# A change to a kernel

A Trainium2 kernel in raw Bass. Each change is traced through the code before it is run; then its result is given, and at the end why.

## The kernel

This version passes the check below.

~~~python
from contextlib import ExitStack
import concourse.bass as bass
from concourse import mybir
F32 = mybir.dt.float32
I32 = mybir.dt.int32
ALU = mybir.AluOpType
ACT = mybir.ActivationFunctionType
P = 128
Q = 32
F = 27
D = 128
PACK = P // Q
HF = (F - 1) // 2
SLOTS = HF + 1
NC = (SLOTS + PACK - 1) // PACK
SPARE = Q - F
R = 125
MAXC = 10
SCALARS = (2, 5, 7)
HOT = 8
EARLY = (0, 0, 2, 2, 2, 1, 1, 2)
def bottom_places():
    places, first = [], 0
    used = SLOTS % PACK
    if used:
        places.append((0, Q * (PACK - used), Q * used, NC - 1))
        first = Q * (PACK - used)
    for k in range(SLOTS):
        count = min(SPARE, D - first)
        if count > 0:
            places.append((first, count, Q * (k % PACK) + F, k // PACK))
            first += count
    assert first == D
    return places
def build_tower(nc, bottom, ids, ids_hot, tables, gathered, hot, w_bottom, w_inter, b1, w2, b2, w3, ident_in, hot_row_in, mask_in, out):
    B = bottom.shape[0]
    T = B // P
    N1 = w_inter.shape[2]
    M1 = N1 // P
    N2 = w2.shape[2]
    M2 = N2 // P
    G = len(gathered)
    H = len(hot)
    GROUPS = [list(range(f, min(f + 4, G))) for f in range(0, G, 4)]
    NG = len(GROUPS)
    NROWS = 3
    NTAB = 4
    HALF = Q // 2
    chunks = [tables[f].shape[0] // R for f in hot]
    WT = max(chunks) * D
    before = [sum(chunks[:n]) for n in range(H + 1)]
    NOV, NOS = 6, 4
    NDIST = 2
    by_vector = [(n, c) for n in range(H) for c in range(chunks[n]) if c % 8 not in SCALARS]
    by_scalar = [(n, c) for n in range(H) for c in range(chunks[n]) if c % 8 in SCALARS]
    def chunk_number(made, j):
        n, c = made[j]
        return before[n] + c
    def made_before(made, n, c=0):
        return sum(m < (n, c) for m in made)
    F32R = mybir.dt.float32r
    with ExitStack() as ctx:
        def sb(name, shape, dt=F32):
            return ctx.enter_context(nc.sbuf_tensor(name, shape, dt))
        def ps(name, shape):
            return ctx.enter_context(nc.psum_tensor(name, shape, F32))
        def sem(name):
            return ctx.enter_context(nc.semaphore(name))
        ids_sb = sb("ids_sb", [P, T, F], I32)
        rows = sb("rows", [P, NROWS, G, D])
        xt = sb("xt", [D, T, P, F])
        bot = sb("bot", [P, T, D])
        bot_t = sb("bot_t", [D, T, P])
        ident = sb("ident", [P, P])
        wb = sb("wb", [P, 2, N1])
        wbs = sb("wbs", [P, N1])
        wi = sb("wi", [P, NC, N1])
        w2_sb = sb("w2_sb", [P, M1, N2])
        w3_sb = sb("w3_sb", [P, M2])
        b1_sb = sb("b1_sb", [P, M1])
        b2_sb = sb("b2_sb", [P, M2])
        z = sb("z", [P, NC, T, P])
        h1 = sb("h1", [P, 2, M1, P])
        h2 = sb("h2", [P, 2, M2, P])
        y_sb = sb("y_sb", [1, B])
        mask = sb("mask", [P, NC], I32)
        hot_row = sb("hot_row", [P, 2, 2, MAXC])
        ids_i = sb("ids_i", [H, B], I32)
        ids_r = sb("ids_r", [H, B], F32R)
        spread = sb("spread", [H, H, P], F32R)
        tab = sb("tab", [R, NTAB, WT])
        tab_hi = sb("tab_hi", [R, 3, WT], F32R)
        tab_lo = sb("tab_lo", [R, 3, WT], F32R)
        onehot_v = sb("onehot_v", [R, NOV, B], F32R)
        onehot_s = sb("onehot_s", [R, NOS, B], F32R)
        distance = sb("distance", [R, NDIST, B])
        NTP = 2
        HM = M1 // 2
        tp = [ps(f"tp{k}", [P, 4, P]) for k in range(NTP)]
        gram = ps("gram", [P, Q, Q])
        h1_bank = [ps(f"h1_bank{k}", [P, 512]) for k in range(2)]
        h1_ps = [h1_bank[k][:, 0:HM * P].rearrange("p (m b) -> p m b", m=HM) for k in range(2)]
        h2_ps = ps("h2_ps", [P, 512])
        y_ps = ps("y_ps", [P, 512])
        ids_ps_v = [h2_ps, y_ps]
        ids_ps_s = [gram[:, k * HALF:(k + 1) * HALF, :].rearrange("p q c -> p (q c)") for k in range(2)]
        hot_ps = h1_bank
        last_h2_ps = [h2_ps[:, 0:P], tp[0][:, 0, :]]
        ids_in = sem("ids_in")
        ident_in_s = sem("ident_in")
        bot_in = sem("bot_in")
        wb_in = sem("wb_in")
        wi_in = sem("wi_in")
        w2_in = sem("w2_in")
        small_in = sem("small_in")
        row_in = [[sem(f"row_in{t}_{g}") for g in range(NG)] for t in range(T)]
        ids_hot_in = sem("ids_hot_in")
        hot_row_in_s = sem("hot_row_in_s")
        mask_in_s = sem("mask_in_s")
        tab_in = [sem(f"tab_in{k}") for k in range(NTAB)]
        ids_cast = sem("ids_cast")
        ids_v_spread = sem("ids_v_spread")
        ids_s_spread = sem("ids_s_spread")
        hi_ready = sem("hi_ready")
        lo_ready = sem("lo_ready")
        onehot_v_ready = sem("onehot_v_ready")
        onehot_s_ready = sem("onehot_s_ready")
        distance_ready = sem("distance_ready")
        onehot_used = sem("onehot_used")
        hot_copied = sem("hot_copied")
        turned = sem("turned")
        tp_copied_v = sem("tp_copied_v")
        tp_copied_s = sem("tp_copied_s")
        wbs_ready = sem("wbs_ready")
        wbs_placed = sem("wbs_placed")
        bottom_placed = sem("bottom_placed")
        z_zeroed = sem("z_zeroed")
        gram_ready = sem("gram_ready")
        far_columns = sem("far_columns")
        packed = sem("packed")
        h1_done = sem("h1_done")
        h1_v_ready = sem("h1_v_ready")
        h1_s_ready = sem("h1_s_ready")
        h2_done = sem("h2_done")
        h2_ready = sem("h2_ready")
        y_done = sem("y_done")
        y_ready = sem("y_ready")
        last_h2_done = sem("last_h2_done")
        last_h2_ready = [sem(f"last_h2_ready{m}") for m in range(M2)]
        out_done = sem("out_done")
        def bank(t, g):
            return 1 + t * NG + g
        early_before = [sum(EARLY[:n]) for n in range(H + 1)]
        EARLY_BANKS = early_before[H]
        def early(n):
            return range(early_before[n], early_before[n + 1])
        def copied_by(n):
            return (tp_copied_v, n // 2 + 1) if n % 2 == 0 else (tp_copied_s, (n + 1) // 2)
        def evacuate(copy, eng, n):
            eng.wait_ge(turned, n + 1)
            if n == 0:
                return copy(bot_t[:, :, :], tp[0][:, 0:T, :])
            t, g = (n - 1) // NG, (n - 1) % NG
            fs = GROUPS[g]
            src = tp[n % NTP][:, 0:len(fs), :].rearrange("d f b -> d b f")
            return copy(xt[:, t, :, fs[0]:fs[-1] + 1], src)
        def pack_operands(t, s, g, first):
            n = len(range(g, SLOTS, PACK))
            src = gram[Q * s:Q * s + F, :, first + g:first + g + PACK * (n - 1) + 1:PACK].rearrange("i q c -> i c q")
            return z[Q * g:Q * g + F, 0:n, t, Q * s:Q * s + Q], src, n
        block = ctx.enter_context(nc.Block())
        @block.sync
        def _(sp):
            sp.dma_start(ids_sb[:, :, :], ids.rearrange("(t p) f -> p t f", p=P)).then_inc(ids_in, 16)
            def load_table(n):
                src = tables[hot[n]].rearrange("(p c) d -> p (c d)", c=chunks[n])
                for p0, p1 in ((0, R // 16 * 16), (R // 16 * 16, R)):
                    sp.dma_start(tab[p0:p1, n % NTAB, 0:chunks[n] * D], src[p0:p1, :]).then_inc(tab_in[n % NTAB], 16)
            sp.dma_start(ids_i[:, :], ids_hot).then_inc(ids_hot_in, 16)
            sp.dma_start(ident[:, :], ident_in).then_inc(ident_in_s, 16)
            load_table(0)
            sp.dma_start(hot_row[:, :, :, :], hot_row_in).then_inc(hot_row_in_s, 16)
            for n in range(1, min(NTAB, H)):
                load_table(n)
            sp.dma_start(bot[:, :, :], bottom.rearrange("(t p) d -> p t d", p=P)).then_inc(bot_in, 16)
            sp.dma_start(wb[:, :, :], w_bottom).then_inc(wb_in, 16)
            for n in range(NTAB, H):
                sp.wait_ge(hi_ready, n - NTAB + 1)
                sp.wait_ge(lo_ready, n - NTAB + 1)
                load_table(n)
            sp.dma_start(wi[:, :, :], w_inter).then_inc(wi_in, 16)
            sp.dma_start(mask[:, :], mask_in).then_inc(mask_in_s, 16)
            sp.wait_ge(z_zeroed, 1)
            sp.wait_ge(*copied_by(0))
            for row, count, p, c in bottom_places():
                sp.dma_start(z[p:p + count, c, :, :], bot_t[row:row + count, :, :]).then_inc(bottom_placed, 16)
            sp.wait_ge(wi_in, 16)
            sp.wait_ge(wbs_ready, 1)
            for row, count, p, c in bottom_places():
                sp.dma_start(wi[p:p + count, c, :], wbs[row:row + count, :]).then_inc(wbs_placed, 16)
            sp.dma_start(b1_sb[:, :], b1).then_inc(small_in, 16)
            sp.dma_start(b2_sb[:, :], b2).then_inc(small_in, 16)
            sp.dma_start(w3_sb[:, :], w3).then_inc(small_in, 16)
            sp.dma_start(w2_sb[:, :, :], w2).then_inc(w2_in, 16)
            sp.wait_ge(y_ready, T)
            sp.dma_start(out.rearrange("b o -> o b"), y_sb[:, :]).then_inc(out_done, 16)
            sp.wait_ge(out_done, 16)
        @block.gpsimd
        def _(pool):
            pool.wait_ge(ids_in, 16)
            for t in range(T):
                for g, fs in enumerate(GROUPS):
                    if t >= NROWS:
                        pool.wait_ge(turned, bank(t - NROWS, g) + 1)
                    for k in fs:
                        f = gathered[k]
                        pool.indirect_dma_start(
                            rows[:, t % NROWS, k, :], None, tables[f],
                            bass.IndirectOffsetOnAxis(ap=ids_sb[:, t, f:f + 1], axis=0),
                        ).then_inc(row_in[t][g], 16)
        @block.tensor
        def _(pe):
            def spread_ids(n):
                if n == 0:
                    pe.wait_ge(ids_cast, 2)
                if n >= 2:
                    pe.wait_ge(onehot_v_ready, made_before(by_vector, n - 1))
                    pe.wait_ge(onehot_s_ready, made_before(by_scalar, n - 1))
                pe.matmul(ids_ps_v[n % 2][0:R, :], spread[:, n, 0:R], ids_r[:, :], start=True,
                          stop=True).then_inc(ids_v_spread, 1)
                pe.matmul(ids_ps_s[n % 2][0:R, :], spread[:, n, 0:R], ids_r[:, :],
                          start=True,
                          stop=True).then_inc(ids_s_spread, 1)
            def turn_bank(n):
                if n >= NTP:
                    pe.wait_ge(*copied_by(n - NTP))
                if n == 0:
                    pe.wait_ge(ident_in_s, 16)
                    pe.wait_ge(bot_in, 16)
                    sources = [bot[:, t, :] for t in range(T)]
                else:
                    t, g = (n - 1) // NG, (n - 1) % NG
                    pe.wait_ge(row_in[t][g], 16 * len(GROUPS[g]))
                    sources = [rows[:, t % NROWS, f, :] for f in GROUPS[g]]
                for k, source in enumerate(sources):
                    last = pe.transpose(tp[n % NTP][:, k, :], source, ident[:, :])
                last.then_inc(turned, 1)
            for n in range(min(2, H)):
                spread_ids(n)
            for n in range(H):
                pe.wait_ge(hi_ready, n + 1)
                if n >= 2:
                    pe.wait_ge(hot_copied, n - 1)
                for c in range(chunks[n]):
                    if (n, c) in by_vector:
                        j = by_vector.index((n, c))
                        pe.wait_ge(onehot_v_ready, j + 1)
                        onehot = onehot_v[:, j % NOV, :]
                    else:
                        j = by_scalar.index((n, c))
                        pe.wait_ge(onehot_s_ready, j + 1)
                        onehot = onehot_s[:, j % NOS, :]
                    cols = slice(c * D, (c + 1) * D)
                    pe.matmul(hot_ps[n % 2][:, :], tab_hi[:, n % 3, cols], onehot, start=(c == 0), stop=False)
                    if c == 0:
                        pe.wait_ge(lo_ready, n + 1)
                    pe.matmul(hot_ps[n % 2][:, :], tab_lo[:, n % 3, cols], onehot,
                              start=False, stop=(c == chunks[n] - 1)).then_inc(onehot_used, 1)
                    for k, b in enumerate(early(n)):
                        if c == 2 + 3 * k:
                            turn_bank(b)
                if n + 2 < H:
                    spread_ids(n + 2)
            def turn(t, groups):
                for g in groups:
                    if bank(t, g) >= EARLY_BANKS:
                        turn_bank(bank(t, g))
            def grams(t):
                pe.wait_ge(*copied_by(bank(t, NG - 1)))
                pe.wait_ge(*copied_by(bank(t, NG - 2)))
                if t == 0:
                    pe.wait_ge(hot_copied, H)
                    pe.wait_ge(onehot_s_ready, len(by_scalar))
                if t >= 1:
                    pe.wait_ge(packed, PACK * t)
                for pair in (range(0, PACK // 2), range(PACK // 2, PACK)):
                    for q in range(Q):
                        for s in pair:
                            x = xt[:, t, Q * s + q, :]
                            last = pe.matmul(gram[Q * s:Q * s + F, q, 0:F], x, x, start=True, stop=True)
                    last.then_inc(gram_ready, 1)
            def layer1(t, m):
                if m == 0:
                    if t == 0:
                        pe.wait_ge(wbs_placed, 16 * len(bottom_places()))
                        pe.wait_ge(bottom_placed, 16 * len(bottom_places()))
                    pe.wait_ge(packed, PACK * (t + 1))
                if t >= 1 and m % HM == 0:
                    pe.wait_ge(h1_s_ready if m == 0 else h1_v_ready, t)
                psum, cols = h1_ps[m // HM][:, m % HM, :], slice(m * P, (m + 1) * P)
                for c in range(NC):
                    last = pe.matmul(psum, wi[:, c, cols], z[:, c, t, :], start=(c == 0), stop=(c == NC - 1))
                if m % HM == HM - 1:
                    last.then_inc(h1_done, 1)
            def layer2(t):
                if t == 0:
                    pe.wait_ge(w2_in, 16)
                pe.wait_ge(h1_s_ready, t + 1)
                pe.wait_ge(h1_v_ready, t + 1)
                if t == 0:
                    pe.wait_ge(onehot_v_ready, len(by_vector))
                if t >= 1:
                    pe.wait_ge(h2_ready, t)
                for m in range(M2):
                    for c in range(M1):
                        last = pe.matmul(h2_ps[:, m * P:(m + 1) * P], w2_sb[:, c, m * P:(m + 1) * P],
                                         h1[:, t % 2, c, :], start=(c == 0), stop=(c == M1 - 1))
                last.then_inc(h2_done, 1)
            def layer3(t):
                if t == 0:
                    pe.wait_ge(small_in, 48)
                pe.wait_ge(h2_ready, t + 1)
                if t >= 1:
                    pe.wait_ge(y_ready, t)
                for m in range(M2):
                    last = pe.matmul(y_ps[0:1, 0:P], w3_sb[:, m:m + 1], h2[:, t % 2, m, :],
                                     start=(m == 0), stop=(m == M2 - 1))
                last.then_inc(y_done, 1)
            for t in range(T):
                turn(t, [0, 1])
                if t >= 1:
                    layer1(t - 1, 0)
                turn(t, [2])
                if t >= 1:
                    layer1(t - 1, 1)
                turn(t, [3])
                if t >= 1:
                    for m in range(HM, M1):
                        layer1(t - 1, m)
                if t >= 2:
                    layer3(t - 2)
                turn(t, range(4, NG))
                grams(t)
                if t >= 1:
                    layer2(t - 1)
            layer3(T - 2)
            t = T - 1
            for m in range(M1):
                layer1(t, m)
            pe.wait_ge(h2_ready, t)
            for c in range(M1):
                if c % HM == 0:
                    pe.wait_ge(h1_s_ready if c == 0 else h1_v_ready, T)
                for m in range(M2):
                    last = pe.matmul(last_h2_ps[m], w2_sb[:, c, m * P:(m + 1) * P], h1[:, t % 2, c, :],
                                     start=(c == 0), stop=(c == M1 - 1))
                    if c == M1 - 1:
                        last.then_inc(last_h2_done, 1)
            pe.wait_ge(y_ready, t)
            for m in range(M2):
                pe.wait_ge(last_h2_ready[m], 1)
                last = pe.matmul(y_ps[0:1, 0:P], w3_sb[:, m:m + 1], h2[:, t % 2, m, :],
                                 start=(m == 0), stop=(m == M2 - 1))
            last.then_inc(y_done, 1)
        @block.vector
        def _(dve):
            dve.wait_ge(ids_hot_in, 16)
            dve.tensor_copy(ids_r[:, :], ids_i[:, :]).then_inc(ids_cast, 1)
            dve.memset(z[0:Q * (SLOTS % PACK), NC - 1, :, :], 0.0).then_inc(z_zeroed, 1)
            def split_low(n):
                dve.wait_ge(hi_ready, n + 1)
                if n >= 3:
                    dve.wait_ge(onehot_used, before[n - 2])
                w = chunks[n] * D
                dve.tensor_tensor(tab_lo[:, n % 3, 0:w], tab[:, n % NTAB, 0:w], tab_hi[:, n % 3, 0:w].bitcast(F32),
                                  ALU.subtract).then_inc(lo_ready, 1)
            def move_banks(banks):
                for n in banks:
                    if n % 2 == 0:
                        evacuate(dve.tensor_copy, dve, n).then_inc(tp_copied_v, 1)
            dve.wait_ge(hot_row_in_s, 16)
            for n in range(H):
                dve.wait_ge(ids_v_spread, n + 1)
                for c in range(chunks[n]):
                    if n == 0 and c == 1:
                        split_low(0)
                    if n + 1 < H and c == chunks[n] // 2:
                        split_low(n + 1)
                    if (n, c) not in by_vector:
                        continue
                    j = by_vector.index((n, c))
                    if j >= NOV:
                        dve.wait_ge(onehot_used, chunk_number(by_vector, j - NOV) + 1)
                    dve.tensor_scalar(onehot_v[:, j % NOV, :], ids_ps_v[n % 2][0:R, :],
                                      hot_row[0:R, 0, int(chunks[n] != MAXC), c:c + 1], None,
                                      ALU.is_equal).then_inc(onehot_v_ready, 1)
                move_banks(early(n))
                if n == H - 3:
                    dve.wait_ge(wb_in, 16)
                    dve.tensor_tensor(wbs[:, :], wb[:, 0, :], wb[:, 1, :], ALU.add).then_inc(wbs_ready, 1)
            def move(t, groups):
                move_banks([bank(t, g) for g in groups if bank(t, g) >= EARLY_BANKS])
            def near_columns(t):
                if t == 0:
                    dve.wait_ge(mask_in_s, 16)
                for s in range(PACK):
                    dve.wait_ge(far_columns, PACK * t + s + 1)
                    for g in range(PACK):
                        cells, columns, n = pack_operands(t, s, g, 0)
                        where = mask[Q * g:Q * g + F, 0:n].unsqueeze(2).broadcast_to([F, n, Q])
                        last = dve.copy_predicated(cells, where, columns)
                    last.then_inc(packed, 1)
            def hidden1(t):
                if t == 0:
                    dve.wait_ge(small_in, 48)
                dve.wait_ge(h1_done, 2 * t + 2)
                if t >= 2:
                    dve.wait_ge(h2_done, t - 1)
                for k in range(HM):
                    last = dve.tensor_scalar(h1[:, t % 2, HM + k, :], h1_ps[1][:, k, :], b1_sb[:, HM + k:HM + k + 1],
                                             0.0, ALU.add, ALU.max)
                last.then_inc(h1_v_ready, 1)
            def hidden2(t):
                dve.wait_ge(h2_done, t + 1)
                if t >= 2:
                    dve.wait_ge(y_done, t - 1)
                for m in range(M2):
                    last = dve.tensor_scalar(h2[:, t % 2, m, :], h2_ps[:, m * P:(m + 1) * P],
                                             b2_sb[:, m:m + 1], 0.0, ALU.add, ALU.max)
                last.then_inc(h2_ready, 1)
            def output(t):
                dve.wait_ge(y_done, t + 1)
                dve.tensor_copy(y_sb[0:1, t * P:(t + 1) * P], y_ps[0:1, 0:P]).then_inc(y_ready, 1)
            for t in range(T):
                move(t, [0, 1, 2, 3])
                if t >= 1:
                    hidden1(t - 1)
                if t >= 2:
                    output(t - 2)
                move(t, range(4, NG))
                near_columns(t)
                if t >= 1:
                    hidden2(t - 1)
            output(T - 2)
            hidden1(T - 1)
            dve.wait_ge(last_h2_done, 2)
            dve.wait_ge(y_done, T - 2)
            dve.tensor_scalar(h2[:, (T - 1) % 2, 1, :], last_h2_ps[1], b2_sb[:, 1:2], 0.0,
                              ALU.add, ALU.max).then_inc(last_h2_ready[1], 1)
            output(T - 1)
        @block.scalar
        def _(act):
            def split_high(n):
                act.wait_ge(tab_in[n % NTAB], 32 * (n // NTAB + 1))
                if n >= 3:
                    act.wait_ge(onehot_used, before[n - 2])
                w = chunks[n] * D
                act.copy(tab_hi[:, n % 3, 0:w], tab[:, n % NTAB, 0:w]).then_inc(hi_ready, 1)
            act.wait_ge(ident_in_s, 16)
            act.copy(spread[:, :, :], ident[0:H, 0:H].unsqueeze(2).broadcast_to([H, H, P])).then_inc(ids_cast, 1)
            def onehots(n):
                if n == 0:
                    act.wait_ge(hot_row_in_s, 16)
                act.wait_ge(ids_s_spread, n + 1)
                of_table = range(made_before(by_scalar, n), made_before(by_scalar, n + 1))
                for some in [of_table[k:k + 2] for k in range(0, len(of_table), 2)]:
                    for j in some:
                        c = by_scalar[j][1]
                        if j >= NDIST:
                            act.wait_ge(onehot_s_ready, j - NDIST + 1)
                        act.activation(distance[:, j % NDIST, :], ids_ps_s[n % 2][0:R, :], ACT.Abs,
                                       bias=hot_row[0:R, 1, int(chunks[n] != MAXC), c:c + 1]).then_inc(distance_ready, 1)
                    for j in some:
                        act.wait_ge(distance_ready, j + 1)
                        if j >= NOS:
                            act.wait_ge(onehot_used, chunk_number(by_scalar, j - NOS) + 1)
                        act.activation(onehot_s[:, j % NOS, :], distance[:, j % NDIST, :], ACT.Relu,
                                       bias=1.0, scale=-1.0).then_inc(onehot_s_ready, 1)
            def move_banks(banks):
                for n in banks:
                    if n % 2 == 1:
                        evacuate(act.copy, act, n).then_inc(tp_copied_s, 1)
            for n in range(min(2, H)):
                split_high(n)
            onehots(0)
            for n in range(H):
                if n + 1 < H:
                    onehots(n + 1)
                if n + 2 < H:
                    split_high(n + 2)
                move_banks(early(n))
                act.wait_ge(onehot_used, before[n + 1])
                act.copy(xt[:, :, :, G + n], hot_ps[n % 2][:, :].rearrange("d (t b) -> d t b", t=T)).then_inc(hot_copied, 1)
            def move(t, groups):
                move_banks([bank(t, g) for g in groups if bank(t, g) >= EARLY_BANKS])
            def all_far_columns(t):
                if t == 0:
                    act.wait_ge(z_zeroed, 1)
                for s in range(PACK):
                    act.wait_ge(gram_ready, 2 * t + s // (PACK // 2) + 1)
                    for g in range(PACK):
                        cells, columns, _ = pack_operands(t, s, g, HF)
                        last = act.copy(cells, columns)
                    last.then_inc(far_columns, 1)
            def hidden1(t):
                if t == 0:
                    act.wait_ge(small_in, 48)
                act.wait_ge(h1_done, 2 * t + 1)
                if t >= 2:
                    act.wait_ge(h2_done, t - 1)
                for k in range(HM):
                    last = act.activation(h1[:, t % 2, k, :], h1_ps[0][:, k, :], ACT.Relu, bias=b1_sb[:, k:k + 1])
                last.then_inc(h1_s_ready, 1)
            for t in range(T):
                move(t, [0, 1, 2])
                if t >= 1:
                    hidden1(t - 1)
                move(t, range(3, NG))
                all_far_columns(t)
            hidden1(T - 1)
            act.wait_ge(last_h2_done, 1)
            act.wait_ge(y_done, T - 2)
            act.activation(h2[:, (T - 1) % 2, 0, :], last_h2_ps[0], ACT.Relu,
                           bias=b2_sb[:, 0:1]).then_inc(last_h2_ready[0], 1)
def kernel(**inputs):
    import numpy as np
    import concourse.bacc as bacc
    from concourse.bass_utils import run_bass_kernel_spmd
    nc = bacc.Bacc("TRN2", target_bir_lowering=False, num_devices=1)
    w1 = np.asarray(inputs["W_top1"])
    n1 = w1.shape[1]
    tables = [np.asarray(inputs[f"tbl_{f}"]) for f in range(F)]
    hot = sorted(sorted(range(F), key=lambda f: (tables[f].shape[0], f))[:HOT])
    gathered = [f for f in range(F) if f not in hot]
    order = gathered + hot
    w_inter = np.zeros((P, NC, n1), w1.dtype)
    mask = np.zeros((P, NC), np.int32)
    for k in range(SLOTS):
        for r in range(F):
            far = k <= r < k + HF
            mask[Q * (k % PACK) + r, k // PACK] = not far
            if far or (k < SLOTS - 1 and r != k + HF):
                i, j = order[r], order[k + HF if far else k]
                i, j = max(i, j), min(i, j)
                w_inter[Q * (k % PACK) + r, k // PACK] = w1[D + i * (i - 1) // 2 + j]
    c, p = np.arange(MAXC), np.arange(P)[:, None]
    hot_row = np.stack([p * MAXC + c, p * 8 + c], axis=1)
    hot_row = np.stack([hot_row, -hot_row], axis=1).astype(np.float32)
    w_bottom = np.ascontiguousarray(np.stack([w1[:D], w1[-D:]], axis=1))
    def columns(a):
        a = np.asarray(a)
        return np.ascontiguousarray(a.reshape((a.shape[0] // P, P) + a.shape[1:]).swapaxes(0, 1))
    arrays = {
        "bottom": np.asarray(inputs["r_bottom_mlp_out"]), "ids": np.asarray(inputs["ids"]),
        "w_bottom": w_bottom, "w_inter": w_inter, "b1": columns(inputs["b_top1"]),
        "w2": columns(inputs["W_top2"]), "b2": columns(inputs["b_top2"]),
        "w3": columns(np.asarray(inputs["W_top3"])[:, 0]), "ident": np.eye(P, dtype=np.float32),
    }
    arrays["ids_hot"] = np.ascontiguousarray(arrays["ids"].T[hot])
    arrays["hot_row"] = hot_row
    arrays["mask"] = mask
    for f in range(F):
        arrays[f"tbl_{f}"] = tables[f]
    ap = {k: nc.dram_tensor(k + "_dram", a.shape, mybir.dt.from_np(a.dtype), kind="ExternalInput").ap() for k, a in arrays.items()}
    out = nc.dram_tensor("y_dram", (arrays["bottom"].shape[0], 1), F32, kind="ExternalOutput").ap()
    build_tower(nc, ap["bottom"], ap["ids"], ap["ids_hot"], [ap[f"tbl_{f}"] for f in range(F)], gathered, hot,
                ap["w_bottom"], ap["w_inter"],
                ap["b1"], ap["w2"], ap["b2"], ap["w3"], ap["ident"], ap["hot_row"], ap["mask"], out)
    r = run_bass_kernel_spmd(nc, [{k + "_dram": a for k, a in arrays.items()}], core_ids=[0])
    return r.results[0]["y_dram"]
~~~

## The check

Each version is built for the chip and then run in the instruction-level simulator with its race detector on. The run must end, and the outputs must be finite and agree with the reference within bounds. A version can fail by a data race, a semaphore race, a deadlock, NaN or inf, wrong values, a read of memory that it has not written, or a refusal by the build. The simulator fills memory that was never written with NaN and refuses most reads of bytes that still belong to an earlier tile.

## Change 1, to the kernel above

~~~diff
--- before.py
+++ after.py
@@ -150,6 +150,9 @@
         out_done = sem("out_done")
         def bank(t, g):
             return 1 + t * NG + g
+        AHEAD = [{}, {0: bank(2, 0), 1: bank(2, 1), 3: bank(2, 2)}, {0: bank(3, 0), 2: bank(3, 1)},
+                 {0: bank(3, 2), 2: bank(3, 3)}]
+        AHEAD_BANKS = [n for banks in AHEAD for n in banks.values()]
         early_before = [sum(EARLY[:n]) for n in range(H + 1)]
         EARLY_BANKS = early_before[H]
         def early(n):
@@ -273,7 +276,7 @@
                     spread_ids(n + 2)
             def turn(t, groups):
                 for g in groups:
-                    if bank(t, g) >= EARLY_BANKS:
+                    if bank(t, g) >= EARLY_BANKS and bank(t, g) not in AHEAD_BANKS:
                         turn_bank(bank(t, g))
             def grams(t):
                 pe.wait_ge(*copied_by(bank(t, NG - 1)))
@@ -281,9 +284,9 @@
                 if t == 0:
                     pe.wait_ge(hot_copied, H)
                     pe.wait_ge(onehot_s_ready, len(by_scalar))
-                if t >= 1:
-                    pe.wait_ge(packed, PACK * t)
                 for pair in (range(0, PACK // 2), range(PACK // 2, PACK)):
+                    if t >= 1:
+                        pe.wait_ge(packed, PACK * (t - 1) + pair[-1] + 1)
                     for q in range(Q):
                         for s in pair:
                             x = xt[:, t, Q * s + q, :]
@@ -326,23 +329,23 @@
                     last = pe.matmul(y_ps[0:1, 0:P], w3_sb[:, m:m + 1], h2[:, t % 2, m, :],
                                      start=(m == 0), stop=(m == M2 - 1))
                 last.then_inc(y_done, 1)
-            for t in range(T):
-                turn(t, [0, 1])
-                if t >= 1:
-                    layer1(t - 1, 0)
-                turn(t, [2])
-                if t >= 1:
-                    layer1(t - 1, 1)
-                turn(t, [3])
-                if t >= 1:
-                    for m in range(HM, M1):
-                        layer1(t - 1, m)
+            turn(0, range(NG))
+            turn(1, range(NG))
+            grams(0)
+            for t in range(1, T):
+                if t < T - 1:
+                    grams(t)
+                for m in range(M1):
+                    layer1(t - 1, m)
+                    if m in AHEAD[t]:
+                        turn_bank(AHEAD[t][m])
+                layer2(t - 1)
                 if t >= 2:
                     layer3(t - 2)
-                turn(t, range(4, NG))
-                grams(t)
-                if t >= 1:
-                    layer2(t - 1)
+                if t + 1 < T - 1:
+                    turn(t + 1, range(NG))
+            turn(T - 1, range(NG))
+            grams(T - 1)
             layer3(T - 2)
             t = T - 1
             for m in range(M1):
@@ -399,7 +402,8 @@
                     dve.wait_ge(wb_in, 16)
                     dve.tensor_tensor(wbs[:, :], wb[:, 0, :], wb[:, 1, :], ALU.add).then_inc(wbs_ready, 1)
             def move(t, groups):
-                move_banks([bank(t, g) for g in groups if bank(t, g) >= EARLY_BANKS])
+                move_banks([bank(t, g) for g in groups
+                            if bank(t, g) >= EARLY_BANKS and bank(t, g) not in AHEAD_BANKS])
             def near_columns(t):
                 if t == 0:
                     dve.wait_ge(mask_in_s, 16)
@@ -431,16 +435,21 @@
             def output(t):
                 dve.wait_ge(y_done, t + 1)
                 dve.tensor_copy(y_sb[0:1, t * P:(t + 1) * P], y_ps[0:1, 0:P]).then_inc(y_ready, 1)
-            for t in range(T):
-                move(t, [0, 1, 2, 3])
-                if t >= 1:
-                    hidden1(t - 1)
+            move(0, range(NG))
+            move(1, range(NG))
+            near_columns(0)
+            for t in range(1, T):
+                if t < T - 1:
+                    near_columns(t)
+                move_banks(AHEAD[t].values())
+                hidden1(t - 1)
+                hidden2(t - 1)
                 if t >= 2:
                     output(t - 2)
-                move(t, range(4, NG))
-                near_columns(t)
-                if t >= 1:
-                    hidden2(t - 1)
+                if t + 1 < T - 1:
+                    move(t + 1, range(NG))
+            move(T - 1, range(NG))
+            near_columns(T - 1)
             output(T - 2)
             hidden1(T - 1)
             dve.wait_ge(last_h2_done, 2)
@@ -492,7 +501,8 @@
                 act.wait_ge(onehot_used, before[n + 1])
                 act.copy(xt[:, :, :, G + n], hot_ps[n % 2][:, :].rearrange("d (t b) -> d t b", t=T)).then_inc(hot_copied, 1)
             def move(t, groups):
-                move_banks([bank(t, g) for g in groups if bank(t, g) >= EARLY_BANKS])
+                move_banks([bank(t, g) for g in groups
+                            if bank(t, g) >= EARLY_BANKS and bank(t, g) not in AHEAD_BANKS])
             def all_far_columns(t):
                 if t == 0:
                     act.wait_ge(z_zeroed, 1)
@@ -511,12 +521,19 @@
                 for k in range(HM):
                     last = act.activation(h1[:, t % 2, k, :], h1_ps[0][:, k, :], ACT.Relu, bias=b1_sb[:, k:k + 1])
                 last.then_inc(h1_s_ready, 1)
-            for t in range(T):
-                move(t, [0, 1, 2])
-                if t >= 1:
-                    hidden1(t - 1)
-                move(t, range(3, NG))
-                all_far_columns(t)
+            move(0, range(NG))
+            move(1, range(NG))
+            all_far_columns(0)
+            for t in range(1, T):
+                if t < T - 1:
+                    all_far_columns(t)
+                move_banks(n for m, n in AHEAD[t].items() if m < HM)
+                hidden1(t - 1)
+                move_banks(n for m, n in AHEAD[t].items() if m >= HM)
+                if t + 1 < T - 1:
+                    move(t + 1, range(NG))
+            move(T - 1, range(NG))
+            all_far_columns(T - 1)
             hidden1(T - 1)
             act.wait_ge(last_h2_done, 1)
             act.wait_ge(y_done, T - 2)
~~~

### Trace

1. Hunks in order.
 - Helper hunk: adds `AHEAD` and `AHEAD_BANKS`, indices of transpose banks.
 - PE `turn`: skips banks in `AHEAD_BANKS`.
 - PE `grams`: the single `packed` wait becomes one wait per pair of quadrants (PSUM `gram`).
 - PE main loop: reordered; `grams(t)` comes before `layer1(t-1)`, with AHEAD turns between layer1 pieces (`tp`, `h1_bank`, `h2_ps`, `y_ps`).
 - DVE `move` filter, then DVE main loop reordered.
 - ACT `move` filter, then ACT main loop reordered.

2. Sizes. G = 27-8 = 19, so `GROUPS` has sizes 4,4,4,4,3 and NG=5. `hot_ps` is 512 wide and takes B columns, so B=512 and T=4. The old loop ran `layer1(t-1, 0)`, `layer1(t-1, 1)`, then `range(HM, M1)`, so HM=2 and M1=4; `last_h2_ps` has two entries, so M2=2. `bank(t,g)` = 1+5t+g. `EARLY` sums to 10, so banks 0..9 are early. `AHEAD` is {}, {0:11,1:12,3:13}, {0:16,2:17}, {0:18,2:19}. Every key is below M1=4, and the list has an entry for each t up to 3.

3. Is every remaining bank turned once and in order? PE: `turn(0)` nothing; `turn(1)` gives 10. t=1: 11, 12, 13 among layer1(0), then `turn(2)` gives 14, 15. t=2: 16, 17. t=3: 18, 19, and afterwards `turn(3)` gives 20. The order is 10..20 without gaps, so `turned >= n+1` keeps its meaning.

4. Do the copies follow the same order? DVE takes even banks: 10 from `move(1)`, 12 in t=1, 14 from `move(2)`, 16 in t=2, 18 in t=3, 20 from `move(3)`. ACT takes odd banks: 11 before `hidden1(0)` (key 0 < HM), 13 after it (key 3), 15 from `move(2)`, 17 after `hidden1(1)`, 19 after `hidden1(2)`. Both are ascending, so `copied_by`'s counts n//2+1 and (n+1)//2 name the right copies. The generator passed to `move_banks` is consumed at once, so its `t` is current.

5. Does a pair-wise `packed` wait let PE overwrite gram cells still being read? At t=1 the waits are 0+1+1=2 and 0+3+1=4; at t=2, 6 and 8; at t=3, 10 and 12. `near_columns` adds one per s, after `wait_ge(far_columns, PACK * t + s + 1)`. So `packed >= 2` means that ACT and DVE have finished s=0,1, that is, partitions 0..63. The pair-0 matmuls write only `gram[Q*s:Q*s+F, ...]` for s=0,1.

6. ACT or DVE may still read s=2,3 in the same two PSUM banks. Is that a bank conflict? The Trainium skill's PSUM page says a collision needs the same bank and the same 32-partition quadrant, and that different quadrants of one bank ran clean. Pair 0 writes quadrants 0 and 1, while the readers are in 2 and 3. The same page puts the bits cleared by `start=True` on the written quadrants only, and each gram matmul is a whole group, so no partial sum is lost. The s=2,3 data survives until the second wait.

7. Could ACT read gram cells too early? `all_far_columns(t)` waits `gram_ready >= 2*t + s//2 + 1`, and PE increments twice per grams in order t=0,1,2,3. Far(1) waits for 3 and 4. A pair-0 increment for t=1 takes the count to 3, which no t=0 wait needs in order to pass, since far(0) waits only for 1 and 2, already reached.

8. Are xt's columns complete before each grams? grams(0) waits banks 5 and 4, grams(1) banks 10 and 9, grams(2) 15 and 14, grams(3) 20 and 19. Each pair covers one DVE and one ACT copy, each queue being in order, so all earlier banks are covered. Hot columns are guarded by `hot_copied, H` in grams(0), which still comes first.

9. Deadlock, t=1. PE: grams(1) needs bank 10 (DVE copies it before near(0)) and packed up to 4, which needs near(0) and far(0), fed by grams(0). Then layer1(0,0) and turn 11 (needs copy 9, early); layer1(0,1), giving h1_done=1; turn 12 (copy 10); layer1(0,2..3), giving h1_done=2; turn 13 needs copy 11. ACT does far(1) first, which needs gram_ready 4 from grams(1), already issued, then copies 11. DVE does near(1), copies 12, then `hidden1(0)`. layer2(0) needs h1_s_ready and h1_v_ready 1, both free to happen. Turn 14 needs copy 12; turn 15 needs copy 13, after ACT's hidden1(0). No cycle.

10. t=2. grams(2) needs copies 14 (DVE after `hidden2(0)`, which needs h2_done 1 from layer2(0), already issued) and 15. layer1(1,0) needs packed 8 and h1_s_ready 1. Turn 16 needs copy 14; turn 17 needs copy 15. ACT's hidden1(1) needs h1_done 3, posted after layer1(1,1) and before turn 17. DVE copies 16, then hidden1(1) at h1_done 4, hidden2(1) at h2_done 2, output(0) at y_done 1. PE's layer2(1) comes before layer3(0), so both are supplied.

11. t=3 and tail. layer1(2) needs packed 12 from near(2), which DVE issued in t=2. Turn 18 needs copy 16; turn 19 needs 17, after ACT's hidden1(1). layer2(2) needs h2_ready 2; layer3(1) needs y_ready 1 from output(0), both earlier in DVE's stream. Turn 20 needs copy 18; grams(3) needs 20 and 19. layer3(2) needs h2_ready 3 and y_ready 2 from output(1), issued before `move(T-1)`. Then output(2) at y_done 3 after near(3). Final layer1(3) needs packed 16 and h1 readiness 3. All are reachable.

12. Buffer reuse. h1 slot 0 at hidden1(2): `h2_done >= 1`, so layer2(0) has read it. h2 slot 0 at hidden2(2): `y_done >= 1`, so layer3(0) has read it. In the tail h2 slot 1 waits y_done 2, after layer3(1). layer2(t) waits h2_ready t before overwriting `h2_ps`; layer3 waits y_ready t.

13. Do aliased PSUM users still end first? `ids_ps_s` on gram: grams(0) waits all `onehot_s_ready`. `hot_ps` on `h1_bank`: layer1(0) follows grams(0), which waited `hot_copied, H`. `ids_ps_v` on h2_ps and y_ps: layer2(0) waits `onehot_v_ready, len(by_vector)`, and the first layer3 now comes at t=2, later still. `last_h2_ps[1]` is in `tp[0]`, whose last user, bank 20, was waited for by grams(3).

14. Gather rows: t=3 reuses slot 0 after `turned >= bank(0, g)+1`, banks that are all early. PE's turn 16 waits `row_in[3][0]`, and Pool depends only on early turns. `layer1(0)` keeps the `wbs_placed` and `bottom_placed` waits, and SP waits on nothing later than early work before them.

15. z is indexed by t, so near(1) and far(1) write other bytes than layer1(0) reads; layer1(t) waits packed 4(t+1).

16. Forecast: a pass. The riskiest new access is pair 0 of grams(t) writing `gram` while s=2,3 of the previous t are still read. It is closed by `pe.wait_ge(packed, PACK * (t - 1) + pair[-1] + 1)` together with the quadrant rule.

Verdict before the run: it passes the check (chance of passing: 92 in 100).

### Result

The version passed the check.

## Why change 1 passed

A near version failed with a data race:

~~~text
PsumBankConflict: PSUM bank conflict (core 0): PE WRITE(tp0) and the earlier DVE READ(tp0) both use PSUM bank 0, partitions 0-31, and nothing orders them: the earlier instruction is DVE instruction #59 and engine PE is only synchronized with DVE instructions through #58.
Prior Instruction I-1510 : DVE TensorCopy wait:S[turned]>=11 out=[dt.float32@xt_set+3472:[[13824, 128], [27, 128], [1, 3]]] in=[dt.float32@tp0_set:[[512, 128], [1, 128], [128, 3]]]  update:S[tp_copied_v]++1
[cut]
~~~

From that version to this one:

~~~diff
--- before.py
+++ after.py
@@ -151,6 +151,6 @@
         def bank(t, g):
             return 1 + t * NG + g
-        AHEAD = [{}, {1: bank(2, 0), 3: bank(2, 1), 7: bank(2, 2)}, {1: bank(3, 0), 5: bank(3, 1)},
-                 {1: bank(3, 2), 5: bank(3, 3)}]
+        AHEAD = [{}, {0: bank(2, 0), 1: bank(2, 1), 3: bank(2, 2)}, {0: bank(3, 0), 2: bank(3, 1)},
+                 {0: bank(3, 2), 2: bank(3, 3)}]
         AHEAD_BANKS = [n for banks in AHEAD for n in banks.values()]
         early_before = [sum(EARLY[:n]) for n in range(H + 1)]
@@ -335,5 +335,4 @@
             for t in range(1, T):
                 if t < T - 1:
-                    turn(t, range(NG))
                     grams(t)
                 for m in range(M1):
@@ -344,4 +343,6 @@
                 if t >= 2:
                     layer3(t - 2)
+                if t + 1 < T - 1:
+                    turn(t + 1, range(NG))
             turn(T - 1, range(NG))
             grams(T - 1)
@@ -440,5 +441,4 @@
             for t in range(1, T):
                 if t < T - 1:
-                    move(t, range(NG))
                     near_columns(t)
                 move_banks(AHEAD[t].values())
@@ -447,4 +447,6 @@
                 if t >= 2:
                     output(t - 2)
+                if t + 1 < T - 1:
+                    move(t + 1, range(NG))
             move(T - 1, range(NG))
             near_columns(T - 1)
@@ -525,9 +527,10 @@
             for t in range(1, T):
                 if t < T - 1:
-                    move(t, range(NG))
                     all_far_columns(t)
                 move_banks(n for m, n in AHEAD[t].items() if m < HM)
                 hidden1(t - 1)
                 move_banks(n for m, n in AHEAD[t].items() if m >= HM)
+                if t + 1 < T - 1:
+                    move(t + 1, range(NG))
             move(T - 1, range(NG))
             all_far_columns(T - 1)
~~~

The easiest place to break was the count of bank turns once the loop was rebuilt. `turn(1, range(NG))` before the loop already turns bank 10, because it covers banks 6 to 10, of which 6 to 9 are early and 10 is not in `AHEAD_BANKS`. In this version the loop calls `turn(t + 1, range(NG))` and every key of `AHEAD` is below M1, so every bank is turned once, 10 to 20 in order. The next writer of `tp[0]` after bank 10 is then bank 12, whose `pe.wait_ge(*copied_by(n - NTP))` waits for the copy of bank 10.

The near version called `turn(t, range(NG))` at the top of the loop. The printed hunks leave the lines before the loop unchanged, so at t=1 bank 10 was turned a second time. That turn waits only for the copy of bank 8. The message fits: the DVE copy waits `turned>=11`, writes three features (the last group of t=1) and reads `tp0`, while PE writes `tp0` unordered with it. The rule is from the message and from the Trainium skill's PSUM page: two engines on one bank and quadrant need an order. The near version had a second fault that this message does not report: with M1=4 its keys 5 and 7 are never reached by `for m in range(M1)`, so PE would never turn banks 13, 17 and 19.

The new early gram writes are safe as well: `pe.wait_ge(packed, PACK * (t - 1) + pair[-1] + 1)` frees the pair's own quadrants, and the remaining readers use others.

On a chip. No chip run of this version is shown, and a pass in the simulator leaves that open.

The trace in hindsight. The forecast was right. Step 3 decided it, by listing each bank from 10 to 20 as turned once; steps 5 and 6 closed the gram overlap with packed values 2 and 4, 6 and 8, 10 and 12. Recounting finds one loose statement: step 1 puts `grams(t)` before `layer1(t-1)`, which holds for t=1 and 2 only, since `grams(T - 1)` runs after `layer1(2)`, as step 11 has it. The pass agrees with steps 9 to 11 that no wait cycle exists. The message's 13824 is 4 × 128 × 27, which supports T=4 in step 2. M1=4 was inferred from the old loop's ranges, as the weight shapes are not printed. Collision freedom across quadrants rests on the skill page, not on the pass.

To carry over. When a software-pipelined loop gains a prologue, list every ring-buffer fill across prologue, body and tail: each must occur once and in order, because a wait written for slot n - NTP does not protect a repeated fill of n.
